# Gated linear attention with short convolutions, then a mixture-of-experts feed-forward layer

A Trainium2 kernel in raw Bass, and a series of changes to it. Each change is traced through the code, then its result is given.

The kernel normalizes 1024 tokens, runs 16 attention groups over 4 batches each, and then runs 34 experts whose outputs are added into `acc` with per-token gates. For each group a front part projects the tokens on PE, copies the result out on ACT into `xpad`, convolves it with four taps into `sil`, and applies `Silu` and a norm. The units of a group then build masks, decays and a triangular inverse, and the group's output is accumulated through `wo`. SP loads weights into halves chosen by group parity (`wt`, `cw`, `wo`), and the front of the next group is interleaved with the units of the current one. All ordering between the engines comes from explicit semaphores, many of whose thresholds `wait_g`, `wait_u` and `wait_e` compute as increments per group, unit or expert.

## The inputs

The reference program's inputs, by name, type and shape:

~~~text
L0_attn_x: float32 [4, 256, 256]
L0_attn_W_qkvz: float32 [12288, 256]
L0_attn_W_ba: float32 [64, 256]
L0_attn_conv_w: float32 [8192, 4]
L0_attn_dt_bias: float32 [32]
L0_attn_A_log: float32 [32]
L0_attn_norm_w: float32 [128]
L0_attn_W_out: float32 [256, 4096]
L0_ffn_sw1: float32 [2, 256, 176]
L0_ffn_sb1: float32 [2, 176]
L0_ffn_sw2: float32 [2, 176, 256]
L0_ffn_sb2: float32 [2, 256]
L0_ffn_rw1: float32 [32, 256, 176]
L0_ffn_rb1: float32 [32, 176]
L0_ffn_rw2: float32 [32, 176, 256]
L0_ffn_rb2: float32 [32, 256]
L0_ffn_router_w: float32 [256, 32]
L0_ffn_router_b: float32 [32]
~~~

## The kernel

This version passes the check below. Parts that the changes do not touch are left out, as marked.

~~~python
from contextlib import ExitStack
import numpy as np
import concourse.bass as bass
from concourse import mybir
F32 = mybir.dt.float32
F16 = mybir.dt.float16
U8 = mybir.dt.uint8
ALU = mybir.AluOpType
ACT = mybir.ActivationFunctionType
AX = mybir.AxisListType.X
P = 128
B, S, D = 4, 256, 256
TOK = B * S
NT = TOK // P
KT = D // P
HQK, HV, HD = 16, 32, 128
GW = 6 * HD
NLEV = 7
NE, NSH, DH = 34, 2, 176
TOPK = 6
NPAD = 8 - TOPK
MH = DH // 2
EPS_LN, EPS_RMS = 1e-5, 1e-6
KINDS = (2, 3, 1, 0)
FILLS = 20
GD_ST1, GD_LN1, GD_ABS, GD_G, GD_BETA, GD_SCAL = 16, 24, 26, 29, 31, 33
GD_ST2, GD_ST3, GD_LN2, GD_LMAX, GD_GATES, GD_MOE0, GD_ST4, GD_OUT = 49, 74, 82, 85, 107, 111, 127, 136
GP_BIAS, GP_ZERO = 4, 6
C_G, C_BETA, C_NEG, C_ELB = range(4)
# ... lines 30 to 46 left out
def build(nc, x, wqkvz, wba, convw, dtb, alog, normw, wout, w1, b1, w2, b2, rw, rb, c32, eye16, lev, out):
    ctx = ExitStack()
    with ctx:
        def sb(name, shape, dt=F32):
            return ctx.enter_context(nc.sbuf_tensor(name, shape, dt))
        def sem(name):
            return ctx.enter_context(nc.semaphore(name))
        bank = [ctx.enter_context(nc.psum_tensor(f"bank{i}", [P, 512], F32)) for i in range(8)]
        FB = bank[0:2]
        KQ_BANK, KB_BANK = bank[2], bank[3]
        X_BANK, WT_BANK = bank[4], bank[5]
        Y_BANK, R_BANK = bank[6], bank[7]
# ... lines 59 to 73 left out
        alog_sb = sb("alog_sb", [P, HV])
        nw_sb = sb("nw_sb", [P, 1])
        za = sb("za", [P, NT, HV])
        zb = sb("zb", [P, NT, HV])
        zc = sb("zc", [P, NT, HV])
        scal = sb("scal", [P, 4, HV, NT])
        wt = sb("wt", [P, 2, KT, GW])
        wo = sb("wo", [P, 2, 2, D])
        cw = sb("cw", [P, 2, 4, 4])
        xpad = sb("xpad", [P, 4, B, S + 3])
        sil = sb("sil", [P, 4, TOK])
        xn = sil[:, 0:2].rearrange("p a (t d) -> p (a t) d", d=D)
        sq = sb("sq", [P, 2, TOK])
        rs = sq
        kq = sb("kq", [P, 2, B, 2, S])
        vtok = sb("vtok", [P, 2, NT, 2, HD])
        zs = sb("zs", [P, 2, 2, TOK])
        sc = sb("sc", [P, 2, 4, 2, NT])
        gm = sb("gm", [P, 2, 2, 2, P])
        ex = sb("ex", [P, 2, 2, 2, P])
        exb = sb("exb", [P, 2, 2, P])
        kqm = sb("kqm", [P, 2, 2, 2, P])
        cross = sb("cross", [P, 2, 2, P])
        nt = sb("nt", [P, 2, 2, 2, P])
        a32 = sb("a32", [P, 2, 4, P])
# ... lines 99 to 115 left out
        w1s = pads[:, 0:2 * KT * DH].rearrange("p (e k n) -> p e k n", e=2, k=KT)
        w2s = pads[0:MH, 2 * KT * DH:2 * KT * DH + 4 * D].rearrange("p (e k n) -> p e k n", e=2, k=2)
        b1s = sb("b1s", [MH, NE, 2])
        b2s = sb("b2s", [NE, D])
        rws = sb("rws", [P, KT, NE - NSH])
        rbs = sb("rbs", [P, NE - NSH])
        hid = kq[0:MH].rearrange("p q b k s -> p (q b k s)").rearrange("p (e m t) -> p e m t", e=2, m=2)
        lg = sb("lg", [P, NT, 34])
        lrep = sb("lrep", [P, NT, 34])
        m8 = sb("m8", [P, NT, 8])
        red = sb("red", [P, NT])
        gates = sb("gates", [P, NT, NE])
        gT = sb("gT", [NE, TOK])
        s_const, s_w, s_wload, s_mconst, s_out = map(sem, ("s_const", "s_w", "s_wload", "s_mconst", "s_out"))
        s_w2load = sem("s_w2load")
        s_wload2 = sem("s_wload2")
        s_wload_odd = sem("s_wload_odd")
        s_ln, s_lna, s_tp, s_tpe, s_ba, s_gd, s_ga, s_gp = map(
            sem, ("s_ln", "s_lna", "s_tp", "s_tpe", "s_ba", "s_gd", "s_ga", "s_gp"))
        s_levm = sem("s_levm")
        s_apart = {e: sem(f"s_apart{n}") for n, e in enumerate((nc.vector.engine, nc.scalar.engine, nc.gpsimd.engine))}
        s_fill, s_empty, s_conv, s_silu, s_sq, s_rs, s_kq, s_sc, s_wos = map(
            sem, ("s_fill", "s_empty", "s_conv", "s_silu", "s_sq", "s_rs", "s_kq", "s_sc", "s_wos"))
        s_gm, s_kk, s_arg, s_mask, s_cross, s_exp, s_at, s_nt, s_l16, s_a32, s_tu = map(
            sem, ("s_gm", "s_kk", "s_arg", "s_mask", "s_cross", "s_exp", "s_at", "s_nt", "s_l16", "s_a32", "s_tu"))
        s_x, s_xev, s_wm, s_wtm, s_tup, s_uup, s_u32 = map(
            sem, ("s_x", "s_xev", "s_wm", "s_wtm", "s_tup", "s_uup", "s_u32"))
        s_y, s_y0, s_a, s_r, s_vn, s_p, s_r1, s_o, s_hsq, s_hz, s_ss, s_ln2, s_rr, s_ht, s_op, s_acc = map(
            sem, ("s_y", "s_y0", "s_a", "s_r", "s_vn", "s_p", "s_r1", "s_o", "s_hsq", "s_hz", "s_ss", "s_ln2",
                  "s_rr", "s_ht", "s_op", "s_acc"))
        s_mh, s_mr, s_mo, s_ma = map(sem, ("s_mh", "s_mr", "s_mo", "s_ma"))
        block = ctx.enter_context(nc.Block())
        def grp(gg, off, per, n):
            v = per * off + n
            return v if gg is None else gg * (2 * per) + v
        def wait_g(eng, s, G, per, n):
            gg, off = G
            if gg is None and per * off + n <= 0:
                return
            eng.wait_ge(s, grp(gg, off, per, n))
        def wait_u(eng, s, U, per, n):
            (gg, off), b = U
            wait_g(eng, s, (gg, off), 4 * per, per * b + n)
        def apart(eng):
            eng.sem_inc(s_apart[eng.engine], 1)
        def before(G, k):
            return (G[0], G[1] - k)
        def wait_e(eng, s, ee, p, per, n):
            v = per * p + n
            if isinstance(ee, int):
                if 2 * per * ee + v > 0:
                    eng.wait_ge(s, 2 * per * ee + v)
            else:
                eng.wait_ge(s, ee * (2 * per) + v)
        def experts(eng, expert):
            expert(0, 0)
            expert(0, 1)
            with eng.Fori(1, NE // 2) as ee:
                expert(ee, 0)
                expert(ee, 1)
        SLOT = [("lev", 0), ("y", 0), ("front", 0), ("lev", 1), ("front", 1), ("lev", 2), ("p", 0), ("front", 2),
                ("lev", 3), ("y", 1), ("front", 3), ("lev", 4), ("o", 0), ("pre", 0), ("lev", 5), ("o", 1),
                ("front", 4), ("lev", 6), ("front", 5)]
        FRONT = {
# ... lines 180 to 187 left out
        FILL_AT = [i for key in sorted(FRONT) for s, i in FRONT[key] if s == "fill"]
        RANK = {n: r for r, n in enumerate(FILL_AT)}
        def run(engine_steps, G, front):
            F = (G[0], G[1] + 1)
# ... lines 192 to 206 left out
        def whole_front(engine_steps, F):
            for key in sorted(FRONT):
                for part, n in FRONT[key]:
                    engine_steps[part](F, n)
        def attention(eng, engine_steps):
            whole_front(engine_steps, (None, 0))
            run(engine_steps, (None, 0), True)
            run(engine_steps, (None, 1), True)
            with eng.Fori(1, HQK // 2 - 1) as gg:
                run(engine_steps, (gg, 0), True)
                run(engine_steps, (gg, 1), True)
            run(engine_steps, (None, HQK - 2), True)
            run(engine_steps, (None, HQK - 1), False)
        def nothing(_, __):
            pass
        def group_index(G):
            return G[1] if G[0] is None else G[0] * 2 + G[1]
        @block.sync
        def _(sp):
            sp.dma_start(xs[:], x.rearrange("(t p) d -> p t d", p=P)).then_inc(s_const, 16)
            sp.dma_start(cst[:], c32).then_inc(s_const, 16)
            sp.dma_start(eye[:], eye16).then_inc(s_const, 16)
            sp.dma_start(sq[:].rearrange("p k t -> p (k t)")[:, 0:10 * P], lev.rearrange("p k i -> p (k i)")).then_inc(s_const, 16)
            sp.dma_start(wba_sb[:], wba.rearrange("(k p) n -> p k n", p=P)).then_inc(s_const, 16)
            sp.dma_start(dtb_sb[:], dtb.partition_broadcast(P)).then_inc(s_const, 16)
            sp.dma_start(alog_sb[:], alog.partition_broadcast(P)).then_inc(s_const, 16)
            sp.dma_start(nw_sb[:], normw).then_inc(s_const, 16)
            def load_group(F):
                q = F[1] % 2
                f = group_index(F)
                s = s_w if q == 0 else s_wload_odd
                wait_g(sp, s_fill, before(F, 2), FILLS, RANK[11] + 1)
                sp.dma_start(wt[:, q], wqkvz[:, :, bass.ds(f, 1), :].rearrange("p k o n -> p k (o n)")
                             ).then_inc(s, 16)
                wait_g(sp, s_conv, before(F, 2), 16, 16)
                sp.dma_start(cw[:, q], convw[:, bass.ds(f, 1)].rearrange("p o k c -> p (o k) c")).then_inc(s, 16)
                wait_g(sp, s_op, before(F, 2), 4, 4)
                sp.dma_start(wo[:, q], wout[:, bass.ds(f, 1)].rearrange("p o v n -> p (o v) n")).then_inc(s, 16)
            load_group((None, 0))
            load_group((None, 1))
            with sp.Fori(1, HQK // 2) as gg:
                load_group((gg, 0))
                load_group((gg, 1))
            sp.dma_start(b1s[:], b1).then_inc(s_mconst, 16)
            sp.dma_start(b2s[:], b2).then_inc(s_mconst, 16)
            sp.dma_start(rws[:], rw.rearrange("(k p) n -> p k n", p=P)).then_inc(s_mconst, 16)
            sp.dma_start(rbs[:], rb.partition_broadcast(P)).then_inc(s_mconst, 16)
            def load_expert(ee, p):
                s = (s_wload, s_wload2)[p]
                e = ee * 2 + p
                wait_e(sp, s_mo, ee, p, 4, -4)
                sp.dma_start(w1s[:, p], w1[bass.ds(e, 1)].rearrange("o (k p) n -> p (o k) n", p=P)).then_inc(s, 16)
                sp.dma_start(w2s[:, p], w2[bass.ds(e, 1)].rearrange("o (k p) n -> p (o k) n", p=MH)).then_inc(s, 16)
            sp.wait_ge(s_conv, 16 * HQK)
            experts(sp, load_expert)
            sp.wait_ge(s_gd, GD_OUT)
            sp.dma_start(out.rearrange("(t p) d -> p t d", p=P), acc[:]).then_inc(s_out, 16)
            sp.wait_ge(s_out, 16)
        def wait_weights(eng, F):
            gg, off = F
            s = s_w if off % 2 == 0 else s_wload_odd
            n = 48 * (off // 2 + 1)
            eng.wait_ge(s, n if gg is None else gg * 48 + n)
        @block.tensor
        def _(pe):
            pe.wait_ge(s_const, 128)
            def transpose_tokens(first, ready, ready_value):
                for n in range(4):
                    k, half = n // 2, n % 2
                    pe.wait_ge(ready, ready_value)
                    if n >= 2:
                        pe.wait_ge(s_tpe, first + n - 1)
                    for m in range(4):
                        mm = nc.tensor.transpose(FB[n % 2][:, m * P:(m + 1) * P],
                                                 xn[:, 4 * half + m, k * P:(k + 1) * P], ident)
                    mm.then_inc(s_tp, 1)
# ... lines 283 to 292 left out
            pe.wait_ge(s_gd, GD_SCAL)
            def fill(F, n):
                q = F[1] % 2
                r = RANK[n]
                dst = FB[r % 2]
                wait_g(pe, s_empty, F, FILLS, r - 1)
                if n < 12:
                    if n == 0:
# ... lines 301 to 307 left out
                elif n < 16:
                    wait_g(pe, s_sq, F, 2, (n - 12) // 2 + 1)
                    half = n % 2
                    mm = nc.tensor.matmul(dst[:, :], ones, sq[:, (n - 12) // 2, half * 512:(half + 1) * 512],
                                          start=True, stop=True)
                else:
                    wait_g(pe, s_silu, F, 2, 1)
                    for m in range(4):
                        t, v = 2 * (n - 16) + m // 2, m % 2
                        mm = nc.tensor.transpose(dst[:, m * P:(m + 1) * P], sil[:, v, t * P:(t + 1) * P], ident)
                mm.then_inc(s_fill, 1)
            def pre(U, _):
                (G, b), w, q = U, U[1] % 2, U[0][1] % 2
                wait_g(pe, s_kq, G, 2, 2)
                wait_u(pe, s_exp, (G, b - 1), 2, 2)
                kqf = kq[:, q, b].rearrange("p k s -> p (k s)")
                nc.tensor.matmul(KQ_BANK[:, :], kq[:, q, b, 0, 0:P], kqf, start=True, stop=True).then_inc(s_kk, 1)
                wait_u(pe, s_gm, U, 1, 1)
                nc.tensor.matmul(KB_BANK[:, 0:256], kq[:, q, b, 0, P:S], kq[:, q, b, :, P:S], start=True, stop=True)
                nc.tensor.matmul(KB_BANK[:, 256:512], ones, gm[:, w, :, 1, :], start=True, stop=True
                                 ).then_inc(s_kk, 1)
                wait_u(pe, s_cross, U, 1, 1)
                nc.tensor.matmul(KQ_BANK[:, :], below, gm[:, w].rearrange("p v c i -> p (v c i)"),
                                 start=True, stop=True).then_inc(s_arg, 1)
            def level(U, n):
                w = U[1] % 2
# ... lines 334 to 373 left out
            def y(U, c):
                (G, b), w, q = U, U[1] % 2, U[0][1] % 2
                if c == 0:
                    wait_u(pe, s_u32, U, 1, 1)
                    wait_g(pe, s_empty, G, FILLS, FILLS)
                    wait_u(pe, s_ln2, (G, b - 1), 1, 1)
                else:
# ... lines 381 to 400 left out
            def p(U, _):
                w = U[1] % 2
                wait_u(pe, s_vn, U, 6, 4)
                nc.tensor.matmul(R_BANK[:, 0:256], cross[:, w, 0], v0s[:].rearrange("p v d -> p (v d)"),
                                 start=True, stop=True).then_inc(s_p, 1)
            def o(U, k):
# ... lines 407 to 421 left out
                else:
                    wait_u(pe, s_ht, U, 1, 1)
                    wait_g(pe, s_wos, G, 1, 1)
                    for c in range(2):
                        for v in range(2):
# ... lines 427 to 451 left out
            def expert(ee, p):
# ... lines 453 to 463 left out
                for i in range(4):
                    wait_e(pe, s_mr, ee, p, 4, 2 if i < 2 else 4)
                    wait_e(pe, s_ma, ee, p, 8, 2 * i - 6)
                    for t in (2 * i, 2 * i + 1):
                        for k in range(2):
                            mm = nc.tensor.matmul(bank[4 + i][:, (t % 2) * D:(t % 2 + 1) * D],
                                                  hid[:, p, k, t * P:(t + 1) * P], w2s[:, p, k, :],
                                                  start=(k == 0), stop=(k == 1))
                    mm.then_inc(s_mo, 1)
            experts(pe, expert)
        @block.scalar
        def _(act):
            act.wait_ge(s_const, 128)
            act.wait_ge(s_gp, GP_BIAS)
            def rsqrt_var(value, count):
                act.wait_ge(s_gd, value)
                nc.scalar.activation(lnv[:, :], mv[:, :, 1], ACT.Ln, bias=bias[:, 0:1]).then_inc(s_lna, 1)
                act.wait_ge(s_lna, count)
                nc.scalar.activation(rstd[:, :], lnv[:, :], ACT.Exp, scale=-0.5).then_inc(s_lna, 1)
            def copy_transposed(first):
                for n in range(4):
                    k, half = n // 2, n % 2
                    act.wait_ge(s_tp, first + n + 1)
                    nc.scalar.copy(xnT[:, k, half * 512:(half + 1) * 512], FB[n % 2][:, :]).then_inc(s_tpe, 1)
            rsqrt_var(GD_ST1, 1)
            copy_transposed(0)
            act.wait_ge(s_ba, 1)
            ba = bank[2][:, :].rearrange("p (t k h) -> p t k h", k=2, h=HV)
            nc.scalar.activation(za[:], ba[:, :, 0], ACT.Exp, scale=-1.0).then_inc(s_ga, 1)
            nc.scalar.activation(alog_sb[:], alog_sb[:], ACT.Exp).then_inc(s_ga, 1)
            act.wait_ge(s_gd, GD_ABS)
            nc.scalar.activation(zc[:], zc[:], ACT.Exp, scale=-1.0).then_inc(s_ga, 1)
            act.wait_ge(s_ga, 3)
            nc.scalar.activation(zc[:], zc[:], ACT.Ln, bias=1.0).then_inc(s_ga, 1)
            act.wait_ge(s_ba, 3)
            act.wait_ge(s_gd, GD_BETA)
            nc.scalar.activation(za[:].rearrange("p t h -> p (t h)"), bank[3][:, 0:256], ACT.Exp).then_inc(s_ga, 1)
            nc.scalar.activation(zb[:].rearrange("p t h -> p (t h)"), bank[4][:, 0:256], ACT.Exp).then_inc(s_ga, 1)
            def fill(F, n):
                q = F[1] % 2
                r = RANK[n]
                src = FB[r % 2]
                wait_g(act, s_fill, F, FILLS, r + 1)
                half = n % 2
                if n < 8:
                    i = n // 2
                    wait_g(act, s_conv, before(F, 1), 16, 4 * i + 4)
                    ins = nc.scalar.copy(xpad[:, i, 2 * half:2 * half + 2, 3:S + 3],
                                         src[:, :].rearrange("p (b s) -> p b s", b=2))
                elif n < 12:
                    wait_g(act, s_hz, before(F, 2), 4, 4)
                    ins = nc.scalar.activation(zs[:, q, (n - 8) // 2, half * 512:(half + 1) * 512], src[:, :],
                                               ACT.Silu)
                elif n < 16:
                    i = (n - 12) // 2
                    wait_g(act, s_kq, before(F, 1), 2, i + 1)
                    ins = nc.scalar.activation(rs[:, i, half * 512:(half + 1) * 512], src[:, :], ACT.Ln,
                                               bias=bias[:, 1:2])
                else:
                    wait_g(act, s_r, before(F, 2), 8, 8)
                    t = 2 * (n - 16)
                    ins = nc.scalar.copy(vtok[:, q, t:t + 2], src[:, :].rearrange("p (t v d) -> p t v d", t=2, v=2))
                ins.then_inc(s_empty, 1)
            def silu(F, _):
                wait_g(act, s_conv, F, 16, 8)
                nc.scalar.activation(sil[:, 0:2], sil[:, 0:2], ACT.Silu).then_inc(s_silu, 1)
                wait_g(act, s_conv, F, 16, 16)
                nc.scalar.activation(sil[:, 2:4], sil[:, 2:4], ACT.Silu).then_inc(s_silu, 1)
            def norm(F, _):
                wait_g(act, s_empty, F, FILLS, RANK[15] + 1)
                nc.scalar.activation(rs[:, 0], rs[:, 0], ACT.Exp, scale=-0.5).then_inc(s_rs, 1)
                nc.scalar.activation(rs[:, 1], rs[:, 1], ACT.Exp, scale=-0.5, bias=bias[:, 2:3]).then_inc(s_rs, 1)
            def pre(U, _):
                (G, b), w = U, U[1] % 2
                prev2 = (G, b - 2)
                wait_u(act, s_mask, U, 2, 1)
                wait_u(act, s_p, prev2, 1, 1)
                wait_u(act, s_at, prev2, 2, 2)
                nc.scalar.copy(cross[:, w], KQ_BANK[:, :].rearrange("p (k c i) -> p k c i", k=2, c=2)[:, :, 1]
                               ).then_inc(s_cross, 1)
                wait_u(act, s_mask, U, 2, 2)
                nc.scalar.activation(exb[:, w], KB_BANK[:, 256:512].rearrange("p (v i) -> p v i", v=2), ACT.Exp
                                     ).then_inc(s_exp, 1)
                wait_u(act, s_arg, U, 1, 1)
                wait_u(act, s_nt, prev2, 4, 4)
                nc.scalar.activation(ex[:, w].rearrange("p v c i -> p (v c i)"), KQ_BANK[:, :], ACT.Exp
                                     ).then_inc(s_exp, 1)
            def level(U, n):
                w = U[1] % 2
# ... lines 553 to 585 left out
            def o(U, k):
                if k == 0:
                    wait_u(act, s_o, U, 1, 1)
                    nc.scalar.activation(hsq[:, :], R_BANK[:, :], ACT.Square).then_inc(s_hsq, 1)
                    wait_u(act, s_ss, U, 1, 1)
                    wait_u(act, s_ht, (U[0], U[1] - 1), 1, 1)
                    nc.scalar.activation(hrs[:, :], Y_BANK[:, :], ACT.Ln, scale=1.0 / HD, bias=bias[:, 3:4]
                                         ).then_inc(s_ln2, 1)
                    wait_u(act, s_ln2, U, 1, 1)
                    nc.scalar.activation(hrs[:, :], hrs[:, :], ACT.Exp, scale=-0.5).then_inc(s_rr, 1)
            attention(act, {"fill": fill, "conv": nothing, "silu": silu, "sq": nothing, "norm": norm,
                            "pre": pre, "lev": level, "y": y, "p": nothing, "o": o})
# ... lines 598 to 600 left out
            act.wait_ge(s_gd, GD_LMAX)
            nc.scalar.activation(lg[:, :, 2:34], lg[:, :, 2:34], ACT.Exp).then_inc(s_ga, 1)
            for half in range(2):
                act.wait_ge(s_tp, 9 + half)
                nc.scalar.copy(gT[:, half * 512:(half + 1) * 512], FB[half][0:NE, :]).then_inc(s_tpe, 1)
            act.wait_ge(s_tpe, 10)
            def expert(ee, p):
                for half in range(2):
                    for m in range(2):
                        n = 2 * half + m
                        wait_e(act, s_mh, ee, p, 4, n + 1)
                        if n == 0:
                            wait_e(act, s_mo, ee, p, 4, -4)
                        apart(act)
                        nc.scalar.activation(hid[:, p, m, half * 512:(half + 1) * 512], bank[n][0:MH, :], ACT.Relu,
                                             bias=b1s[:, bass.ds(ee * 2 + p, 1), m].rearrange("p o -> p (o)")
                                             ).then_inc(s_mr, 1)
# ... lines 618 to 620 left out
        def _(dve):
            done = [0]
            def step(ins):
                done[0] += 1
                ins.then_inc(s_gd, 1)
            def settle():
                dve.wait_ge(s_gd, done[0])
            def statistics(src, at_count):
                for t in range(NT):
                    step(nc.vector.bn_stats(stats[:, t], src[:, t]))
                settle()
                for t in range(NT):
                    step(nc.vector.bn_aggr(mv[:, t], stats[:, t]))
                assert done[0] == at_count
            def normalize(dst, src, ready):
                dve.wait_ge(s_lna, ready)
                settle()
                for t in range(NT):
                    step(nc.vector.tensor_scalar(dst[:, t], src[:, t], mv[:, t, 0:1], rstd[:, t:t + 1],
                                                 ALU.subtract, ALU.mult))
            dve.wait_ge(s_const, 128)
            nc.vector.tensor_copy(levm[:].rearrange("p k i -> p (k i)"),
                                  sq[:].rearrange("p k t -> p (k t)")[:, 0:10 * P]).then_inc(s_levm, 1)
            dve.wait_ge(s_levm, 1)
            statistics(xs, GD_ST1)
# ... lines 646 to 666 left out
            settle()
            step(nc.vector.reciprocal(scal[:, C_BETA], za[:].rearrange("p t h -> p h t")))
            assert done[0] == GD_BETA
            settle()
            dve.wait_ge(s_ga, 6)
            flat = lambda a: a.rearrange("p t h -> p (t h)")
            step(nc.vector.tensor_scalar(flat(scal[:, C_NEG]), flat(za[:]), -1.0, None, ALU.mult))
            step(nc.vector.tensor_tensor(flat(scal[:, C_ELB]), flat(zb[:]), flat(scal[:, C_BETA]), ALU.mult))
            assert done[0] == GD_SCAL
            settle()
            dve.wait_ge(s_gp, GP_ZERO)
            def conv(F, i):
                q = F[1] % 2
                wait_g(dve, s_empty, F, FILLS, RANK[2 * i + 1] + 1)
                if i == 0:
                    wait_weights(dve, F)
                    wait_g(dve, s_fill, before(F, 1), FILLS, FILLS)
                if i == 2:
                    wait_g(dve, s_kq, before(F, 1), 2, 2)
                    wait_g(dve, s_sq, before(F, 1), 2, 2)
                dst = sil[:, i].rearrange("p (b s) -> p b s", b=B)
                nc.vector.tensor_scalar(dst, xpad[:, i, :, 3:S + 3], cw[:, q, i, 3:4], None, ALU.mult
                                        ).then_inc(s_conv, 1)
                for tap in range(3):
                    wait_g(dve, s_conv, F, 16, 4 * i + tap + 1)
                    nc.vector.scalar_tensor_tensor(out=dst, in0=xpad[:, i, :, tap:S + tap],
                                                   scalar=cw[:, q, i, tap:tap + 1], in1=dst,
                                                   op0=ALU.mult, op1=ALU.add).then_inc(s_conv, 1)
            def norm(F, _):
                q, f = F[1] % 2, group_index(F)
                wait_g(dve, s_vn, before(F, 2), 24, 24)
                nc.vector.tensor_copy(sc[:, q], scal[:, :, bass.ds(f * 2, 2), :]).then_inc(s_sc, 1)
                wait_g(dve, s_kk, before(F, 2), 8, 8)
                for i in range(2):
                    wait_g(dve, s_rs, F, 2, i + 1)
                    nc.vector.tensor_tensor(kq[:, q, :, i], sil[:, 2 + i].rearrange("p (b s) -> p b s", b=B),
                                            rs[:, i].rearrange("p (b s) -> p b s", b=B), ALU.mult).then_inc(s_kq, 1)
            def pre(U, _):
                (G, b), w, q = U, U[1] % 2, U[0][1] % 2
                prev2 = (G, b - 2)
                wait_u(dve, s_kk, U, 2, 1)
                wait_u(dve, s_at, prev2, 2, 1)
                wait_u(dve, s_nt, prev2, 4, 4)
                nc.vector.tensor_tensor(kqm[:, w, 0], KQ_BANK[:, :].rearrange("p (k c i) -> p k c i", k=2, c=2)[:, :, 0],
                                        mask2, ALU.mult).then_inc(s_mask, 1)
                wait_u(dve, s_kk, U, 2, 2)
                nc.vector.tensor_tensor(kqm[:, w, 1], KB_BANK[:, 0:256].rearrange("p (k i) -> p k i", k=2),
                                        mask2, ALU.mult).then_inc(s_mask, 1)
                wait_u(dve, s_exp, U, 2, 2)
                wait_u(dve, s_mask, U, 2, 2)
                wait_u(dve, s_a32, prev2, 1, 1)
                wait_g(dve, s_sc, G, 1, 1)
                for v in range(2):
                    for c in range(2):
                        nc.vector.scalar_tensor_tensor(
                            out=nt[:, w, v, c], in0=kqm[:, w, c, 0], scalar=sc[:, q, C_BETA, v, 2 * b + c:2 * b + c + 1],
                            in1=ex[:, w, v, c], op0=ALU.mult, op1=ALU.mult).then_inc(s_nt, 1)
                wait_u(dve, s_nt, U, 4, 4)
                wait_u(dve, s_x, prev2, 6, 6)
                nc.vector.tensor_scalar(l16[:, w].rearrange("p m i -> p (m i)"),
                                        nt[:, w].rearrange("p v c i -> p (v c i)"), -1.0, None, ALU.mult
                                        ).then_inc(s_l16, 1)
            def level(U, n):
# ... lines 730 to 732 left out
                quad = lambda a: a.rearrange("p (m c) -> p m c", m=4)
                wait_u(dve, s_wm, U, 6, n + 1) if n < 6 else None
                if n == 0:
                    wait_u(dve, s_tu, U, 2, 2)
# ... lines 737 to 761 left out
            def y(U, c):
                (G, b), q = U, U[0][1] % 2
                wait_u(dve, s_a, U, 2, c + 1)
                if c == 0:
                    wait_u(dve, s_y, (G, b - 1), 4, 4)
                else:
                    wait_u(dve, s_y, U, 4, 2)
                    wait_u(dve, s_r1, U, 2, 2)
                src = vtok[:, q, 2 * b] if c == 0 else r1[:]
                nc.vector.tensor_tensor(rr[:], src, R_BANK[:, 0:256].rearrange("p (v d) -> p v d", v=2),
                                        ALU.subtract).then_inc(s_r, 1)
            def p(U, _):
                (G, b), q = U, U[0][1] % 2
                wait_u(dve, s_p, U, 1, 1)
                wait_u(dve, s_y, (G, b - 1), 4, 4)
                wait_u(dve, s_r, (G, b - 1), 2, 2)
                for v in range(2):
                    nc.vector.scalar_tensor_tensor(
                        out=r1[:, v], in0=R_BANK[:, v * P:(v + 1) * P], scalar=sc[:, q, C_NEG, v, 2 * b + 1:2 * b + 2],
                        in1=vtok[:, q, 2 * b + 1, v], op0=ALU.mult, op1=ALU.add).then_inc(s_r1, 1)
            def o(U, k):
                (G, b), q = U, U[0][1] % 2
                if k == 0:
                    wait_u(dve, s_hsq, U, 1, 1)
                    wait_u(dve, s_ht, (G, b - 1), 1, 1)
                    nc.vector.tensor_tensor(hz[:].rearrange("p (v s) -> p v s", v=2),
                                            R_BANK[:, :].rearrange("p (v s) -> p v s", v=2),
                                            zs[:, q, :, b * S:(b + 1) * S], ALU.mult).then_inc(s_hz, 1)
                    wait_u(dve, s_hz, U, 1, 1)
                    wait_u(dve, s_rr, U, 1, 1)
# ... lines 792 to 794 left out
                else:
                    wait_u(dve, s_op, U, 1, 1)
                    wait_g(dve, s_acc, before(G, 1), 4, b + 1)
                    nc.vector.tensor_tensor(acc[:, 2 * b:2 * b + 2].rearrange("p t d -> p (t d)"),
                                            acc[:, 2 * b:2 * b + 2].rearrange("p t d -> p (t d)"),
                                            R_BANK[:, :], ALU.add).then_inc(s_acc, 1)
            attention(dve, {"fill": nothing, "conv": conv, "silu": nothing, "sq": nothing, "norm": norm,
                            "pre": pre, "lev": level, "y": y, "p": p, "o": o})
            dve.wait_ge(s_acc, 4 * HQK)
            statistics(acc, GD_ST2)
            normalize(acc, acc, 4)
# ... lines 806 to 844 left out
            def expert(ee, p):
                for i in range(4):
                    wait_e(dve, s_mo, ee, p, 4, i + 1)
                    for t in (2 * i, 2 * i + 1):
                        wait_e(dve, s_ma, ee, p, 8, t - 7)
                        nc.vector.scalar_tensor_tensor(
                            out=acc[:, t], in0=bank[4 + i][:, (t % 2) * D:(t % 2 + 1) * D],
                            scalar=gates[:, t, bass.ds(ee * 2 + p, 1)], in1=acc[:, t], op0=ALU.mult, op1=ALU.add
                        ).then_inc(s_ma, 1)
            experts(dve, expert)
            dve.wait_ge(s_ma, 8 * NE)
            statistics(acc, GD_ST4)
            normalize(acc, acc, 8)
            settle()
            step(nc.vector.tensor_tensor(acc[:], acc[:], xs[:], ALU.add))
            assert done[0] == GD_OUT
        @block.gpsimd
        def _(pool):
            for n, value in enumerate((EPS_LN, HD * EPS_RMS, -0.5 * float(np.log(HD)), EPS_RMS)):
                nc.gpsimd.memset(bias[:, n:n + 1], value).then_inc(s_gp, 1)
            nc.gpsimd.memset(xpad[:, :, :, 0:3], 0.0).then_inc(s_gp, 1)
            nc.gpsimd.memset(acc[:], 0.0).then_inc(s_gp, 1)
            pool.wait_ge(s_const, 128)
            pool.wait_ge(s_gp, GP_ZERO)
            def scale_wo(F, _):
                q = F[1] % 2
                wait_weights(pool, F)
                apart(pool)
                nc.gpsimd.tensor_scalar(wo[:, q], wo[:, q], nw_sb[:, 0:1], None, ALU.mult).then_inc(s_wos, 1)
            def square(F, _):
                wait_g(pool, s_silu, F, 2, 2)
                wait_g(pool, s_kq, before(F, 1), 2, 2)
                for i in range(2):
                    nc.gpsimd.tensor_tensor(sq[:, i], sil[:, 2 + i], sil[:, 2 + i], ALU.mult).then_inc(s_sq, 1)
            def pre(U, _):
                (G, b), w, q = U, U[1] % 2, U[0][1] % 2
                prev2 = (G, b - 2)
                wait_g(pool, s_sc, G, 1, 1)
                wait_u(pool, s_arg, prev2, 1, 1)
                for v in range(2):
                    ins = nc.gpsimd.tensor_tensor(
                        gm[:, w, v], upper.unsqueeze(1).to_broadcast([P, 2, P]),
                        sc[:, q, C_G, v, 2 * b:2 * b + 2].unsqueeze(2).to_broadcast([P, 2, P]), ALU.mult)
                ins.then_inc(s_gm, 1)
                wait_u(pool, s_wtm, prev2, 6, 6)
                wait_u(pool, s_u32, prev2, 1, 1)
                apart(pool)
                nc.gpsimd.tensor_copy(t16[:, w], eye[:]).then_inc(s_tu, 1)
                nc.gpsimd.tensor_copy(u16[:, w], eye[:]).then_inc(s_tu, 1)
                wait_u(pool, s_exp, U, 2, 2)
                wait_u(pool, s_mask, U, 2, 2)
                wait_u(pool, s_cross, U, 1, 1)
                wait_u(pool, s_o, prev2, 1, 1)
                for v in range(2):
                    ins = nc.gpsimd.tensor_tensor(at[:, w, v], kqm[:, w, :, 1], ex[:, w, v], ALU.mult)
                ins.then_inc(s_at, 1)
                nc.gpsimd.tensor_tensor(qx[:, w], cross[:, w, 1:2].to_broadcast([P, 2, P]), exb[:, w], ALU.mult
                                        ).then_inc(s_at, 1)
                wait_u(pool, s_nt, U, 4, 4)
                wait_u(pool, s_a, prev2, 2, 2)
                nc.gpsimd.tensor_tensor(a32[:, w], nt[:, w].rearrange("p v c i -> p (v c) i"),
                                        ident.unsqueeze(1).to_broadcast([P, 4, P]), ALU.add).then_inc(s_a32, 1)
            def level(U, n):
                if n == 6:
                    w = U[1] % 2
                    wait_u(pool, s_uup, U, 7, 7)
                    wait_u(pool, s_y, (U[0], U[1] - 2), 4, 4)
                    apart(pool)
                    nc.gpsimd.tensor_copy(u32[:, w], u16[:, w]).then_inc(s_u32, 1)
            attention(pool, {"fill": nothing, "conv": nothing, "silu": scale_wo, "sq": square, "norm": nothing,
                             "pre": pre, "lev": level, "y": nothing, "p": nothing, "o": nothing})
def kernel(**inputs):
    import concourse.bacc as bacc
    from concourse.bass_utils import run_bass_kernel_spmd
    a = {k: np.asarray(v) for k, v in inputs.items()}
    at = lambda n: a["L0_attn_" + n]
    ff = lambda n: a["L0_ffn_" + n]
    both = lambda n: np.concatenate([ff("s" + n), ff("r" + n)], axis=0)
    c32, eye16, lev = shape_constants()
    wba = at("W_ba").reshape(HQK, 2, 2, D).transpose(1, 0, 2, 3).reshape(2 * HV, D).T
    cw = at("conv_w")
    cq, ck, cv = (c.reshape(HQK, -1, HD, 4) for c in (cw[:2048], cw[2048:4096], cw[4096:]))
    convw = np.concatenate([cv, ck, cq], axis=1).transpose(2, 0, 1, 3)
    feeds = {
        "x": at("x").reshape(TOK, D),
        "wqkvz": at("W_qkvz").T.reshape(KT, P, HQK, GW).transpose(1, 0, 2, 3),
        "wba": wba,
        "convw": convw,
        "dtb": at("dt_bias"),
        "alog": at("A_log"),
        "normw": at("norm_w").reshape(P, 1),
        "wout": at("W_out").reshape(D, HQK, 2, HD).transpose(3, 1, 2, 0),
        "w1": both("w1"),
        "b1": both("b1").reshape(NE, 2, MH).transpose(2, 0, 1),
        "w2": both("w2"),
        "b2": both("b2"),
        "rw": ff("router_w"),
        "rb": ff("router_b"),
        "c32": c32,
        "eye16": eye16,
        "lev": lev,
    }
    nc = bacc.Bacc("TRN2", target_bir_lowering=False, num_devices=1)
    arrays, args = {}, []
    for name, v in feeds.items():
        v = np.ascontiguousarray(v)
        arrays[name] = v
        args.append(nc.dram_tensor(name, v.shape, mybir.dt.from_np(v.dtype), kind="ExternalInput").ap())
    out = nc.dram_tensor("out", (TOK, D), F32, kind="ExternalOutput").ap()
    build(nc, *args, out)
    r = run_bass_kernel_spmd(nc, [arrays], core_ids=[0])
    return r.results[0]["out"].reshape(B, S, D)
~~~

## The check

Each version is built for the chip and then run in the instruction-level simulator with its race detector on. The run must end, and the outputs must be finite and agree with the reference within bounds. A version can fail by a data race (a PSUM bank conflict among them), a semaphore race, a deadlock, NaN or inf, wrong values, a read of memory that it has not written, or a refusal by the build. The simulator fills memory that was never written with NaN and refuses most reads of bytes that still belong to an earlier tile.

## Change 1, to the kernel above

This one passes the check and is taken as given; later changes start from it.

~~~diff
--- before.py
+++ after.py
@@ -134,8 +134,8 @@
             sem, ("s_ln", "s_lna", "s_tp", "s_tpe", "s_ba", "s_gd", "s_ga", "s_gp"))
         s_levm = sem("s_levm")
         s_apart = {e: sem(f"s_apart{n}") for n, e in enumerate((nc.vector.engine, nc.scalar.engine, nc.gpsimd.engine))}
-        s_fill, s_empty, s_conv, s_silu, s_sq, s_rs, s_kq, s_sc, s_wos = map(
-            sem, ("s_fill", "s_empty", "s_conv", "s_silu", "s_sq", "s_rs", "s_kq", "s_sc", "s_wos"))
+        s_fill, s_empty, s_conv, s_vconv, s_silu, s_sq, s_rs, s_kq, s_sc, s_wos = map(
+            sem, ("s_fill", "s_empty", "s_conv", "s_vconv", "s_silu", "s_sq", "s_rs", "s_kq", "s_sc", "s_wos"))
         s_gm, s_kk, s_arg, s_mask, s_cross, s_exp, s_at, s_nt, s_l16, s_a32, s_tu = map(
             sem, ("s_gm", "s_kk", "s_arg", "s_mask", "s_cross", "s_exp", "s_at", "s_nt", "s_l16", "s_a32", "s_tu"))
         s_x, s_xev, s_wm, s_wtm, s_tup, s_uup, s_u32 = map(
~~~

## Change 2, on top of change 1

~~~diff
--- before.py
+++ after.py
@@ -83,6 +83,7 @@
         xpad = sb("xpad", [P, 4, B, S + 3])
         sil = sb("sil", [P, 4, TOK])
         xn = sil[:, 0:2].rearrange("p a (t d) -> p (a t) d", d=D)
+        ptmp = sb("ptmp", [P, TOK])
         sq = sb("sq", [P, 2, TOK])
         rs = sq
         kq = sb("kq", [P, 2, B, 2, S])
@@ -125,7 +126,7 @@
         m8 = sb("m8", [P, NT, 8])
         red = sb("red", [P, NT])
         gates = sb("gates", [P, NT, NE])
-        gT = sb("gT", [NE, TOK])
+        gT = ptmp[0:NE, :]
         s_const, s_w, s_wload, s_mconst, s_out = map(sem, ("s_const", "s_w", "s_wload", "s_mconst", "s_out"))
         s_w2load = sem("s_w2load")
         s_wload2 = sem("s_wload2")
@@ -257,7 +258,8 @@
                 wait_e(sp, s_mo, ee, p, 4, -4)
                 sp.dma_start(w1s[:, p], w1[bass.ds(e, 1)].rearrange("o (k p) n -> p (o k) n", p=P)).then_inc(s, 16)
                 sp.dma_start(w2s[:, p], w2[bass.ds(e, 1)].rearrange("o (k p) n -> p (o k) n", p=MH)).then_inc(s, 16)
-            sp.wait_ge(s_conv, 16 * HQK)
+            sp.wait_ge(s_conv, 8 * HQK)
+            sp.wait_ge(s_vconv, 14 * HQK)
             experts(sp, load_expert)
             sp.wait_ge(s_gd, GD_OUT)
             sp.dma_start(out.rearrange("(t p) d -> p t d", p=P), acc[:]).then_inc(s_out, 16)
@@ -507,7 +509,10 @@
                 half = n % 2
                 if n < 8:
                     i = n // 2
-                    wait_g(act, s_conv, before(F, 1), 16, 4 * i + 4)
+                    if i < 2:
+                        wait_g(act, s_vconv, before(F, 1), 14, 7 * i + 7)
+                    else:
+                        wait_g(act, s_conv, before(F, 1), 8, 4 * (i - 2) + 4)
                     ins = nc.scalar.copy(xpad[:, i, 2 * half:2 * half + 2, 3:S + 3],
                                          src[:, :].rearrange("p (b s) -> p b s", b=2))
                 elif n < 12:
@@ -525,9 +530,9 @@
                     ins = nc.scalar.copy(vtok[:, q, t:t + 2], src[:, :].rearrange("p (t v d) -> p t v d", t=2, v=2))
                 ins.then_inc(s_empty, 1)
             def silu(F, _):
-                wait_g(act, s_conv, F, 16, 8)
+                wait_g(act, s_vconv, F, 14, 14)
                 nc.scalar.activation(sil[:, 0:2], sil[:, 0:2], ACT.Silu).then_inc(s_silu, 1)
-                wait_g(act, s_conv, F, 16, 16)
+                wait_g(act, s_conv, F, 8, 8)
                 nc.scalar.activation(sil[:, 2:4], sil[:, 2:4], ACT.Silu).then_inc(s_silu, 1)
             def norm(F, _):
                 wait_g(act, s_empty, F, FILLS, RANK[15] + 1)
@@ -676,19 +681,20 @@
             settle()
             dve.wait_ge(s_gp, GP_ZERO)
             def conv(F, i):
+                if i < 2:
+                    return
                 q = F[1] % 2
+                first = 4 * (i - 2)
                 wait_g(dve, s_empty, F, FILLS, RANK[2 * i + 1] + 1)
-                if i == 0:
+                if i == 2:
                     wait_weights(dve, F)
-                    wait_g(dve, s_fill, before(F, 1), FILLS, FILLS)
-                if i == 2:
                     wait_g(dve, s_kq, before(F, 1), 2, 2)
                     wait_g(dve, s_sq, before(F, 1), 2, 2)
                 dst = sil[:, i].rearrange("p (b s) -> p b s", b=B)
                 nc.vector.tensor_scalar(dst, xpad[:, i, :, 3:S + 3], cw[:, q, i, 3:4], None, ALU.mult
                                         ).then_inc(s_conv, 1)
                 for tap in range(3):
-                    wait_g(dve, s_conv, F, 16, 4 * i + tap + 1)
+                    wait_g(dve, s_conv, F, 8, first + tap + 1)
                     nc.vector.scalar_tensor_tensor(out=dst, in0=xpad[:, i, :, tap:S + tap],
                                                    scalar=cw[:, q, i, tap:tap + 1], in1=dst,
                                                    op0=ALU.mult, op1=ALU.add).then_inc(s_conv, 1)
@@ -866,11 +872,31 @@
             nc.gpsimd.memset(acc[:], 0.0).then_inc(s_gp, 1)
             pool.wait_ge(s_const, 128)
             pool.wait_ge(s_gp, GP_ZERO)
-            def scale_wo(F, _):
+            def conv(F, i):
+                if i >= 2:
+                    return
                 q = F[1] % 2
-                wait_weights(pool, F)
+                if i == 0:
+                    wait_weights(pool, F)
+                    apart(pool)
+                    nc.gpsimd.tensor_scalar(wo[:, q], wo[:, q], nw_sb[:, 0:1], None, ALU.mult).then_inc(s_wos, 1)
+                    wait_g(pool, s_fill, before(F, 1), FILLS, FILLS)
+                wait_g(pool, s_empty, F, FILLS, RANK[2 * i + 1] + 1)
+                dst = sil[:, i].rearrange("p (b s) -> p b s", b=B)
+                tmp = ptmp[:].rearrange("p (b s) -> p b s", b=B)
+                n = 7 * i
                 apart(pool)
-                nc.gpsimd.tensor_scalar(wo[:, q], wo[:, q], nw_sb[:, 0:1], None, ALU.mult).then_inc(s_wos, 1)
+                nc.gpsimd.tensor_scalar(dst, xpad[:, i, :, 3:S + 3], cw[:, q, i, 3:4], None, ALU.mult
+                                        ).then_inc(s_vconv, 1)
+                for tap in range(3):
+                    n += 1
+                    wait_g(pool, s_vconv, F, 14, n)
+                    apart(pool)
+                    nc.gpsimd.tensor_scalar(tmp, xpad[:, i, :, tap:S + tap], cw[:, q, i, tap:tap + 1], None, ALU.mult
+                                            ).then_inc(s_vconv, 1)
+                    n += 1
+                    wait_g(pool, s_vconv, F, 14, n)
+                    nc.gpsimd.tensor_tensor(dst, dst, tmp, ALU.add).then_inc(s_vconv, 1)
             def square(F, _):
                 wait_g(pool, s_silu, F, 2, 2)
                 wait_g(pool, s_kq, before(F, 1), 2, 2)
@@ -911,7 +937,7 @@
                     wait_u(pool, s_y, (U[0], U[1] - 2), 4, 4)
                     apart(pool)
                     nc.gpsimd.tensor_copy(u32[:, w], u16[:, w]).then_inc(s_u32, 1)
-            attention(pool, {"fill": nothing, "conv": nothing, "silu": scale_wo, "sq": square, "norm": nothing,
+            attention(pool, {"fill": nothing, "conv": conv, "silu": nothing, "sq": square, "norm": nothing,
                              "pre": pre, "lev": level, "y": nothing, "p": nothing, "o": nothing})
 def kernel(**inputs):
     import concourse.bacc as bacc
~~~

The change moves `conv` for `i < 2` and the `wo` scaling into a Pool `conv`, counts the moved convolution on `s_vconv`, lowers `s_conv` to 8 per group, and places `gT` in `ptmp`. Two things are to be checked: whether `s_vconv` orders every reuse of `ptmp` and `dst` on Pool, and whether the `s_conv` wait in `load_group` matches the increments each group makes.

On Pool each `i` raises `s_vconv` once for the first write of `dst` and twice for each of three taps: 7, or 14 per group. Each `wait_g(pool, s_vconv, F, 14, n)` asks for every increment issued before it, so `tmp` is rewritten only after the add that read it. A new group's `dst` stands behind `wait_g(pool, s_fill, before(F, 1), FILLS, FILLS)`. This reuse is ordered.

DVE now returns for `i < 2`, so `s_conv` gains 8 per group. `load_group` keeps `wait_g(sp, s_conv, before(F, 2), 16, 16)`. For group 2 that is 16, which groups 0 and 1 supply. For group 3, with `gg` 1 and offset 1, it is 32 - 16 + 16 = 32, while groups 0 to 2 give 24. The missing 8 belong to group 3.

SP has loaded only `wt` of group 3, so `s_wload_odd` holds 48 + 16 = 64. DVE's `wait_weights(dve, F)` and Pool's `wait_weights(pool, F)` ask for 96. The other 32 come from the `cw` and `wo` loads behind SP's own wait: SP waits for DVE to raise `s_conv`, and DVE cannot do so for group 3 until SP goes on.

Verdict: it deadlocks.

Result: the version deadlocked.

~~~text
DeadlockException: Deadlock detected!
simulate(): machine quiescent with 13 timeline(s) still parked — deadlock:
  Core 0: DVE waits for PE, PE waits for SP, SP waits for DVE.
  The program has branches, so an instruction said to be still to come may never run.
  Core 0: DVE is stuck at I-7583 (EventSemaphore, just before kernel.py:749): s_wm (Sem143) is 49 and must be >= 50. PE I-1594 (Matmult, kernel.py:341) adds 1 on each pass of its loop, and PE is stuck in that loop at I-1603; 95 more instructions would add to it.
  Core 0: PE is stuck at I-1603 (Matmult, kernel.py:307): s_wload_odd (Sem107) is 64 and must be >= 96. SP I-112 (DMACopy, kernel.py:240) adds 16 on each pass of its loop, and SP is stuck in that loop at I-10772; 2 more instructions would add to it.
[cut]
~~~

## Change 3, on top of change 1

~~~diff
--- before.py
+++ after.py
@@ -83,6 +83,7 @@
         xpad = sb("xpad", [P, 4, B, S + 3])
         sil = sb("sil", [P, 4, TOK])
         xn = sil[:, 0:2].rearrange("p a (t d) -> p (a t) d", d=D)
+        ptmp = sb("ptmp", [P, TOK])
         sq = sb("sq", [P, 2, TOK])
         rs = sq
         kq = sb("kq", [P, 2, B, 2, S])
@@ -125,7 +126,7 @@
         m8 = sb("m8", [P, NT, 8])
         red = sb("red", [P, NT])
         gates = sb("gates", [P, NT, NE])
-        gT = sb("gT", [NE, TOK])
+        gT = ptmp[0:NE, :]
         s_const, s_w, s_wload, s_mconst, s_out = map(sem, ("s_const", "s_w", "s_wload", "s_mconst", "s_out"))
         s_w2load = sem("s_w2load")
         s_wload2 = sem("s_wload2")
@@ -238,7 +239,8 @@
                 wait_g(sp, s_fill, before(F, 2), FILLS, RANK[11] + 1)
                 sp.dma_start(wt[:, q], wqkvz[:, :, bass.ds(f, 1), :].rearrange("p k o n -> p k (o n)")
                              ).then_inc(s, 16)
-                wait_g(sp, s_conv, before(F, 2), 16, 16)
+                wait_g(sp, s_conv, before(F, 2), 8, 8)
+                wait_g(sp, s_vconv, before(F, 2), 14, 14)
                 sp.dma_start(cw[:, q], convw[:, bass.ds(f, 1)].rearrange("p o k c -> p (o k) c")).then_inc(s, 16)
                 wait_g(sp, s_op, before(F, 2), 4, 4)
                 sp.dma_start(wo[:, q], wout[:, bass.ds(f, 1)].rearrange("p o v n -> p (o v) n")).then_inc(s, 16)
@@ -257,7 +259,8 @@
                 wait_e(sp, s_mo, ee, p, 4, -4)
                 sp.dma_start(w1s[:, p], w1[bass.ds(e, 1)].rearrange("o (k p) n -> p (o k) n", p=P)).then_inc(s, 16)
                 sp.dma_start(w2s[:, p], w2[bass.ds(e, 1)].rearrange("o (k p) n -> p (o k) n", p=MH)).then_inc(s, 16)
-            sp.wait_ge(s_conv, 16 * HQK)
+            sp.wait_ge(s_conv, 8 * HQK)
+            sp.wait_ge(s_vconv, 14 * HQK)
             experts(sp, load_expert)
             sp.wait_ge(s_gd, GD_OUT)
             sp.dma_start(out.rearrange("(t p) d -> p t d", p=P), acc[:]).then_inc(s_out, 16)
@@ -507,7 +510,10 @@
                 half = n % 2
                 if n < 8:
                     i = n // 2
-                    wait_g(act, s_conv, before(F, 1), 16, 4 * i + 4)
+                    if i < 2:
+                        wait_g(act, s_vconv, before(F, 1), 14, 7 * i + 7)
+                    else:
+                        wait_g(act, s_conv, before(F, 1), 8, 4 * (i - 2) + 4)
                     ins = nc.scalar.copy(xpad[:, i, 2 * half:2 * half + 2, 3:S + 3],
                                          src[:, :].rearrange("p (b s) -> p b s", b=2))
                 elif n < 12:
@@ -525,9 +531,9 @@
                     ins = nc.scalar.copy(vtok[:, q, t:t + 2], src[:, :].rearrange("p (t v d) -> p t v d", t=2, v=2))
                 ins.then_inc(s_empty, 1)
             def silu(F, _):
-                wait_g(act, s_conv, F, 16, 8)
+                wait_g(act, s_vconv, F, 14, 14)
                 nc.scalar.activation(sil[:, 0:2], sil[:, 0:2], ACT.Silu).then_inc(s_silu, 1)
-                wait_g(act, s_conv, F, 16, 16)
+                wait_g(act, s_conv, F, 8, 8)
                 nc.scalar.activation(sil[:, 2:4], sil[:, 2:4], ACT.Silu).then_inc(s_silu, 1)
             def norm(F, _):
                 wait_g(act, s_empty, F, FILLS, RANK[15] + 1)
@@ -676,19 +682,20 @@
             settle()
             dve.wait_ge(s_gp, GP_ZERO)
             def conv(F, i):
+                if i < 2:
+                    return
                 q = F[1] % 2
+                first = 4 * (i - 2)
                 wait_g(dve, s_empty, F, FILLS, RANK[2 * i + 1] + 1)
-                if i == 0:
+                if i == 2:
                     wait_weights(dve, F)
-                    wait_g(dve, s_fill, before(F, 1), FILLS, FILLS)
-                if i == 2:
                     wait_g(dve, s_kq, before(F, 1), 2, 2)
                     wait_g(dve, s_sq, before(F, 1), 2, 2)
                 dst = sil[:, i].rearrange("p (b s) -> p b s", b=B)
                 nc.vector.tensor_scalar(dst, xpad[:, i, :, 3:S + 3], cw[:, q, i, 3:4], None, ALU.mult
                                         ).then_inc(s_conv, 1)
                 for tap in range(3):
-                    wait_g(dve, s_conv, F, 16, 4 * i + tap + 1)
+                    wait_g(dve, s_conv, F, 8, first + tap + 1)
                     nc.vector.scalar_tensor_tensor(out=dst, in0=xpad[:, i, :, tap:S + tap],
                                                    scalar=cw[:, q, i, tap:tap + 1], in1=dst,
                                                    op0=ALU.mult, op1=ALU.add).then_inc(s_conv, 1)
@@ -866,11 +873,31 @@
             nc.gpsimd.memset(acc[:], 0.0).then_inc(s_gp, 1)
             pool.wait_ge(s_const, 128)
             pool.wait_ge(s_gp, GP_ZERO)
-            def scale_wo(F, _):
+            def conv(F, i):
+                if i >= 2:
+                    return
                 q = F[1] % 2
-                wait_weights(pool, F)
+                if i == 0:
+                    wait_weights(pool, F)
+                    apart(pool)
+                    nc.gpsimd.tensor_scalar(wo[:, q], wo[:, q], nw_sb[:, 0:1], None, ALU.mult).then_inc(s_wos, 1)
+                    wait_g(pool, s_fill, before(F, 1), FILLS, FILLS)
+                wait_g(pool, s_empty, F, FILLS, RANK[2 * i + 1] + 1)
+                dst = sil[:, i].rearrange("p (b s) -> p b s", b=B)
+                tmp = ptmp[:].rearrange("p (b s) -> p b s", b=B)
+                n = 7 * i
                 apart(pool)
-                nc.gpsimd.tensor_scalar(wo[:, q], wo[:, q], nw_sb[:, 0:1], None, ALU.mult).then_inc(s_wos, 1)
+                nc.gpsimd.tensor_scalar(dst, xpad[:, i, :, 3:S + 3], cw[:, q, i, 3:4], None, ALU.mult
+                                        ).then_inc(s_vconv, 1)
+                for tap in range(3):
+                    n += 1
+                    wait_g(pool, s_vconv, F, 14, n)
+                    apart(pool)
+                    nc.gpsimd.tensor_scalar(tmp, xpad[:, i, :, tap:S + tap], cw[:, q, i, tap:tap + 1], None, ALU.mult
+                                            ).then_inc(s_vconv, 1)
+                    n += 1
+                    wait_g(pool, s_vconv, F, 14, n)
+                    nc.gpsimd.tensor_tensor(dst, dst, tmp, ALU.add).then_inc(s_vconv, 1)
             def square(F, _):
                 wait_g(pool, s_silu, F, 2, 2)
                 wait_g(pool, s_kq, before(F, 1), 2, 2)
@@ -911,7 +938,7 @@
                     wait_u(pool, s_y, (U[0], U[1] - 2), 4, 4)
                     apart(pool)
                     nc.gpsimd.tensor_copy(u32[:, w], u16[:, w]).then_inc(s_u32, 1)
-            attention(pool, {"fill": nothing, "conv": nothing, "silu": scale_wo, "sq": square, "norm": nothing,
+            attention(pool, {"fill": nothing, "conv": conv, "silu": nothing, "sq": square, "norm": nothing,
                              "pre": pre, "lev": level, "y": nothing, "p": nothing, "o": nothing})
 def kernel(**inputs):
     import concourse.bacc as bacc
~~~

The change moves `conv` for `i < 2` and the `wo` scaling into a `conv` on Pool, counts the moved convolution on `s_vconv`, recounts `s_conv` at 8 per group, and places `gT` in `ptmp`. Two things are to be checked: whether the `s_conv` and `s_vconv` waits in `load_group` cover every read of `cw`, and whether Pool's waits order each write of `sil[:, 0:2]` and `ptmp` after earlier uses.

Pool reads the `cw` coefficients of `i` 0 and 1, and DVE those of 2 and 3. DVE raises `s_conv` 4 times per `i`, 8 per group. Pool raises `s_vconv` 1 + 3 × 2 = 7 times per `i`, 14 per group. For group 2 the `load_group` waits are 16 - 16 + 8 = 8 and 28 - 28 + 14 = 14; for group 3 they are 16 and 28. Each is the full count through the group two earlier, the last user of that half, so every read of `cw` is covered and no load waits for its own group.

Pool's first `dst` write stands behind `wait_g(pool, s_fill, before(F, 1), FILLS, FILLS)`, which counts the PE transposes of `sil` that follow ACT's in-place `Silu`. In group 0 its `s_empty` wait serves, because `copy_transposed(0)` on ACT waited for the transposes of `xn` before any fill. For `i` 1, tap 0 rewrites `tmp` at count 8, and the last add that read it was count 7. ACT writes `gT` after its last `silu` waited for 14 × 16 = 224.

Verdict: it passes the check.

Result: the version passed the check.

## Change 4, on top of change 1

~~~diff
--- before.py
+++ after.py
@@ -83,6 +83,7 @@
         xpad = sb("xpad", [P, 4, B, S + 3])
         sil = sb("sil", [P, 4, TOK])
         xn = sil[:, 0:2].rearrange("p a (t d) -> p (a t) d", d=D)
+        ptmp = sb("ptmp", [P, TOK])
         sq = sb("sq", [P, 2, TOK])
         rs = sq
         kq = sb("kq", [P, 2, B, 2, S])
@@ -125,7 +126,7 @@
         m8 = sb("m8", [P, NT, 8])
         red = sb("red", [P, NT])
         gates = sb("gates", [P, NT, NE])
-        gT = sb("gT", [NE, TOK])
+        gT = ptmp[0:NE, :]
         s_const, s_w, s_wload, s_mconst, s_out = map(sem, ("s_const", "s_w", "s_wload", "s_mconst", "s_out"))
         s_w2load = sem("s_w2load")
         s_wload2 = sem("s_wload2")
@@ -238,7 +239,8 @@
                 wait_g(sp, s_fill, before(F, 2), FILLS, RANK[11] + 1)
                 sp.dma_start(wt[:, q], wqkvz[:, :, bass.ds(f, 1), :].rearrange("p k o n -> p k (o n)")
                              ).then_inc(s, 16)
-                wait_g(sp, s_conv, before(F, 2), 16, 16)
+                wait_g(sp, s_conv, before(F, 2), 8, 8)
+                wait_g(sp, s_vconv, before(F, 2), 14, 14)
                 sp.dma_start(cw[:, q], convw[:, bass.ds(f, 1)].rearrange("p o k c -> p (o k) c")).then_inc(s, 16)
                 wait_g(sp, s_op, before(F, 2), 4, 4)
                 sp.dma_start(wo[:, q], wout[:, bass.ds(f, 1)].rearrange("p o v n -> p (o v) n")).then_inc(s, 16)
@@ -257,7 +259,8 @@
                 wait_e(sp, s_mo, ee, p, 4, -4)
                 sp.dma_start(w1s[:, p], w1[bass.ds(e, 1)].rearrange("o (k p) n -> p (o k) n", p=P)).then_inc(s, 16)
                 sp.dma_start(w2s[:, p], w2[bass.ds(e, 1)].rearrange("o (k p) n -> p (o k) n", p=MH)).then_inc(s, 16)
-            sp.wait_ge(s_conv, 16 * HQK)
+            sp.wait_ge(s_conv, 8 * HQK)
+            sp.wait_ge(s_vconv, 14 * HQK)
             experts(sp, load_expert)
             sp.wait_ge(s_gd, GD_OUT)
             sp.dma_start(out.rearrange("(t p) d -> p t d", p=P), acc[:]).then_inc(s_out, 16)
@@ -507,7 +510,10 @@
                 half = n % 2
                 if n < 8:
                     i = n // 2
-                    wait_g(act, s_conv, before(F, 1), 16, 4 * i + 4)
+                    if i < 2:
+                        wait_g(act, s_vconv, before(F, 1), 14, 7 * i + 7)
+                    else:
+                        wait_g(act, s_conv, before(F, 1), 8, 4 * (i - 2) + 4)
                     ins = nc.scalar.copy(xpad[:, i, 2 * half:2 * half + 2, 3:S + 3],
                                          src[:, :].rearrange("p (b s) -> p b s", b=2))
                 elif n < 12:
@@ -525,9 +531,9 @@
                     ins = nc.scalar.copy(vtok[:, q, t:t + 2], src[:, :].rearrange("p (t v d) -> p t v d", t=2, v=2))
                 ins.then_inc(s_empty, 1)
             def silu(F, _):
-                wait_g(act, s_conv, F, 16, 8)
+                wait_g(act, s_vconv, F, 14, 14)
                 nc.scalar.activation(sil[:, 0:2], sil[:, 0:2], ACT.Silu).then_inc(s_silu, 1)
-                wait_g(act, s_conv, F, 16, 16)
+                wait_g(act, s_conv, F, 8, 8)
                 nc.scalar.activation(sil[:, 2:4], sil[:, 2:4], ACT.Silu).then_inc(s_silu, 1)
             def norm(F, _):
                 wait_g(act, s_empty, F, FILLS, RANK[15] + 1)
@@ -676,19 +682,20 @@
             settle()
             dve.wait_ge(s_gp, GP_ZERO)
             def conv(F, i):
+                if i < 2:
+                    return
                 q = F[1] % 2
+                first = 4 * (i - 2)
                 wait_g(dve, s_empty, F, FILLS, RANK[2 * i + 1] + 1)
-                if i == 0:
+                if i == 2:
                     wait_weights(dve, F)
-                    wait_g(dve, s_fill, before(F, 1), FILLS, FILLS)
-                if i == 2:
                     wait_g(dve, s_kq, before(F, 1), 2, 2)
                     wait_g(dve, s_sq, before(F, 1), 2, 2)
                 dst = sil[:, i].rearrange("p (b s) -> p b s", b=B)
                 nc.vector.tensor_scalar(dst, xpad[:, i, :, 3:S + 3], cw[:, q, i, 3:4], None, ALU.mult
                                         ).then_inc(s_conv, 1)
                 for tap in range(3):
-                    wait_g(dve, s_conv, F, 16, 4 * i + tap + 1)
+                    wait_g(dve, s_conv, F, 8, first + tap + 1)
                     nc.vector.scalar_tensor_tensor(out=dst, in0=xpad[:, i, :, tap:S + tap],
                                                    scalar=cw[:, q, i, tap:tap + 1], in1=dst,
                                                    op0=ALU.mult, op1=ALU.add).then_inc(s_conv, 1)
~~~

The change makes the vector engine's `conv` return for `i < 2`, recounts `s_conv` at 8 per group, adds `s_vconv` waits in `load_group`, `fill`, `silu` and before `experts`, and places `gT` in `ptmp`. Two things are to be checked: whether each remaining `s_conv` wait matches 8 increments per group, and whether some engine writes `sil[:, 0:2]` and raises `s_vconv` 14 times per group.

DVE's remaining convolutions raise `s_conv` to 1 through 4 for `i == 2` and 5 through 8 for `i == 3`. The tap waits, `first + tap + 1` with `first` 0 or 4, ask for 1 to 3 and 5 to 7. `fill` asks for 4 or 8 of the previous group, `silu` for 8, `load_group` for 8 in the group two earlier, and SP before `experts` for 8 × 16 = 128. These match.

For `i < 2` DVE returns before any instruction, and Pool's step table still has `"conv": nothing`. The version it starts from only names `s_vconv`; this diff adds waits on it and no `then_inc`, so it stays 0.

Group 0's fills 0 to 3 pass their `s_vconv` wait, since -14 + 7 and -14 + 14 make `wait_g` return. `silu` then asks for 14, and ACT stops before raising `s_silu`. Pool's `square` needs 2 of it, PE's fills 16 to 19 need 1, and ACT's later fills sit behind the stopped wait. All remain in group 0's front. The second fault, `Silu` on leftover `xn` in `sil[:, 0:2]`, lies behind that wait and is never reached.

Verdict: it deadlocks.

Result: the version deadlocked.

~~~text
DeadlockException: Deadlock detected!
simulate(): machine quiescent with 41 timeline(s) still parked — deadlock:
  core 0 I-10487: parked on SemWait { wait: SyncWait { sync_type: semaphore, id: 120, ant_name: Some("s_fill"), wait_mode: sem_ge_reg, wait_value: None, wait_reg: Some("SP_tmp_73") }, receive_overhead_ns: 0 }
  core 0 I-10560: parked on DeviceAcquire { device: Engine { engine: Activation, component: WAIT_STAGE }, role: OTHER, parts: DeviceParts { mask: 65535, mode: 0 } }
  core 0 I-251: parked on DeviceAcquire { device: Engine { engine: PE, component: WAIT_STAGE }, role: OTHER, parts: DeviceParts { mask: 65535, mode: 0 } }
  core 0 I-251: parked on SemWait { wait: SyncWait { sync_type: semaphore, id: 121, ant_name: Some("s_empty"), wait_mode: sem_ge_imm, wait_value: Some(9), wait_reg: None }, receive_overhead_ns: 29 }
[cut]
~~~
